# A change to a kernel

A Trainium2 kernel in raw Bass. Each change is traced through the code before it is run; then its result is given, and at the end why.

## The inputs

From the reference program:

~~~python
kernel_name = 'mk_sandwich_d1_jaxref_r4_c14b80'
_drawn_inputs = setup_inputs
def setup_inputs(seed: int=0):
    np.random.seed(seed)
    _w = jnp.asarray
    def _L0_attn_setup():
        import jax, jax.numpy as jnp
        import numpy as np
        D_MODEL = 256
        N_HEADS = 16
        HEAD_DIM = D_MODEL // N_HEADS
        MAX_LEN = 512
        BATCH = 2
        SEQ = 512
        key = jax.random.key(seed)
        ks = jax.random.split(key, 10)
        s = 1.0 / np.sqrt(D_MODEL)
        inp = {'x': jax.random.normal(ks[0], (BATCH, SEQ, D_MODEL), dtype=jnp.float32), 'Wq': jax.random.uniform(ks[1], (D_MODEL, D_MODEL), jnp.float32, -s, s), 'bq': jax.random.uniform(ks[2], (D_MODEL,), jnp.float32, -s, s), 'Wk': jax.random.uniform(ks[3], (D_MODEL, D_MODEL), jnp.float32, -s, s), 'bk': jax.random.uniform(ks[4], (D_MODEL,), jnp.float32, -s, s), 'Wv': jax.random.uniform(ks[5], (D_MODEL, D_MODEL), jnp.float32, -s, s), 'bv': jax.random.uniform(ks[6], (D_MODEL,), jnp.float32, -s, s), 'Wo': jax.random.uniform(ks[7], (D_MODEL, D_MODEL), jnp.float32, -s, s), 'bo': jax.random.uniform(ks[8], (D_MODEL,), jnp.float32, -s, s), 'rel_emb': jax.random.normal(ks[9], (MAX_LEN * 2 - 1, HEAD_DIM), dtype=jnp.float32)}
        return inp
    _L0_attn_in = _L0_attn_setup()
    def _L0_ffn_setup():
        import jax, jax.numpy as jnp
        import numpy as np
        B, S, D = (8, 1024, 256)
        E, R, K = (6, 16, 2)
        key = jax.random.key(seed)
        ks = jax.random.split(key, 9)
        sc = 0.02
        return {'x': jax.random.normal(ks[0], (B, S, D), jnp.float32), 'base_W': jax.random.normal(ks[1], (D, D), jnp.float32) * sc, 'base_b': jax.random.normal(ks[2], (D,), jnp.float32) * sc, 'shared_A': jax.random.normal(ks[3], (R, D), jnp.float32) * sc, 'shared_B': jax.random.normal(ks[4], (D, R), jnp.float32) * sc, 'routed_A': jax.random.normal(ks[5], (E, R, D), jnp.float32) * sc, 'routed_B': jax.random.normal(ks[6], (E, D, R), jnp.float32) * sc, 'router_W': jax.random.normal(ks[7], (E, D), jnp.float32) * sc, 'router_b': jax.random.normal(ks[8], (E,), jnp.float32) * sc}
    _L0_ffn_in = _L0_ffn_setup()
    _d = {'L0_attn_x': _L0_attn_in['x'], 'L0_attn_Wq': _L0_attn_in['Wq'], 'L0_attn_bq': _L0_attn_in['bq'], 'L0_attn_Wk': _L0_attn_in['Wk'], 'L0_attn_bk': _L0_attn_in['bk'], 'L0_attn_Wv': _L0_attn_in['Wv'], 'L0_attn_bv': _L0_attn_in['bv'], 'L0_attn_Wo': _L0_attn_in['Wo'], 'L0_attn_bo': _L0_attn_in['bo'], 'L0_attn_rel_emb': _L0_attn_in['rel_emb'], 'L0_ffn_base_W': _L0_ffn_in['base_W'], 'L0_ffn_base_b': _L0_ffn_in['base_b'], 'L0_ffn_shared_A': _L0_ffn_in['shared_A'], 'L0_ffn_shared_B': _L0_ffn_in['shared_B'], 'L0_ffn_routed_A': _L0_ffn_in['routed_A'], 'L0_ffn_routed_B': _L0_ffn_in['routed_B'], 'L0_ffn_router_W': _L0_ffn_in['router_W'], 'L0_ffn_router_b': _L0_ffn_in['router_b']}
    _x0 = _d['L0_attn_x']
    _d['L0_attn_x'] = jax.random.normal(jax.random.fold_in(jax.random.key(seed), 1), (16, 1024, 256), dtype=_x0.dtype)
    del _x0
    return _d
def setup_inputs(seed=0):
    import zlib
    import numpy as np
    out = dict(_drawn_inputs(seed))
    spreads = {}
    factors = {}
    for name, (base, spread) in spreads.items():
        noise = np.random.default_rng([zlib.crc32(name.encode()), seed]).standard_normal(out[name].shape)
        drawn = base * np.exp(spread * noise) if base else spread * noise
        out[name] = jnp.asarray(drawn.astype(out[name].dtype))
    for name, factor in factors.items():
        out[name] = (out[name] * factor).astype(out[name].dtype)
    return out
~~~

## The kernel

This version passes the check below. Parts that the changes do not touch are left out, as marked.

~~~python
from contextlib import ExitStack
import numpy as np
import concourse.bass as bass
from concourse import mybir
B, L, D = 16, 1024, 256
H, HD = 16, 16
MAX_LEN = 512
NREL = 2 * MAX_LEN - 1
E, R = 6, 16
P = 128
NT = B * L // P
TPB = L // P
JC = L // P
NJP = JC // 2
# ... lines 15 to 24 stand in the diff
EPS = 1e-5
NBUF = 3
def buffer(t, g):
    return (t * NG + g) % NBUF
def sandwich_kernel(nc, x, wqT, bq, wkT, bk, wvT, bv, woT, bo, relT, baseT, base_b,
                    shAT, shBT, roAT, roBT, rtT, rtb, out):
    f32, f16 = mybir.dt.float32, mybir.dt.float16
    ALU = mybir.AluOpType
    ACT = mybir.ActivationFunctionType
    AX = mybir.AxisListType
# ... lines 35 to 41 stand in the diff
            return ctx.enter_context(nc.sbuf_tensor(name, shape, dt))
        def sem(name):
            return ctx.enter_context(nc.semaphore(name))
# ... lines 45 to 53 stand in the diff
        one = sb("one", [P, 1])
        w_q = sb("w_q", [P, 2, D])
        w_k = sb("w_k", [P, 2, D])
        w_v = sb("w_v", [P, 2, D])
# ... lines 58 to 61 left out
        w_q2 = sb("w_q2", [P, 2, 2, D], f16)
        w_k2 = sb("w_k2", [P, 2, 2, D], f16)
        w_v2 = sb("w_v2", [P, 2, 2, D], f16)
        w_o2 = sb("w_o2", [P, 2, 2, D], f16)
        w_base2 = sb("w_base2", [P, 2, 2, D], f16)
        w_a2 = sb("w_a2", [P, 2, 2, NH], f16)
        w_b2 = sb("w_b2", [NA, 2, D], f16)
# ... lines 69 to 71 left out
        b_base = sb("b_base", [P, D])
        b_rt = sb("b_rt", [P, E])
        relf = sb("relf", [HD, NREL])
        tf = sb("tf", [HD, NU + 1])
# ... lines 76 to 88 stand in the diff
        parts = sb("parts", [P, NJP, H, 17])
        nmt = sb("nmt", [P, NJP, H])
        nmin = sb("nmin", [P, H])
        dm = sb("dm", [P, NJP, H])
        wst = sb("wst", [P, NJP, H])
        wp = sb("wp", [P, NJP, H, 17])
        osum = sb("osum", [P, H, 17])
        rden = sb("rden", [P, H])
        o = sb("o", [P, H, HD])
        oT = sb("oT", [P, 2, P])
        oT2 = sb("oT2", [P, 2, 2, P], f16)
# ... lines 100 to 102 left out
        xT2 = sb("xT2", [P, 2, 2, P], f16)
# ... lines 104 to 109 left out
        qkh = sb("qkh", [P, 4, P], f16)
        qkl = sb("qkl", [P, 4, P], f16)
# ... lines 112 to 121 left out
        x1T2 = sb("x1T2", [P, 2, 2, P], f16)
# ... lines 123 to 153 left out
        hT2 = sb("hT2", [NA, 2, P], f16)
        osum2 = sb("osum2", [P, 2, H, 17])
        y20 = sb("y20", [P, D])
        y2 = sb("y2", [P, D])
        y2n = sb("y2n", [P, D])
        res = sb("res", [P, D])
# ... lines 160 to 168 stand in the diff
        s_tsplit = sem("s_tsplit")
        s_tst = sem("s_tst")
        s_tws = sem("s_tws")
        s_tw = [sem(f"s_tw{j}") for j in range(NJP)]
        s_ks = [sem(f"s_ks{j}") for j in range(NJP)]
        s_vs = [sem(f"s_vs{j}") for j in range(NJP)]
        s_raw = sem("s_raw")
        s_mask = sem("s_mask")
        s_scores = sem("s_scores")
        s_rmax = sem("s_rmax")
        s_maxT = sem("s_maxT")
        s_nm = sem("s_nm")
        s_shift = sem("s_shift")
        s_exp = sem("s_exp")
        s_pv = sem("s_pv")
        s_ot = sem("s_ot")
        s_ott = sem("s_ott")
        s_part = sem("s_part")
        s_dm = sem("s_dm")
        s_wst = sem("s_wst")
        s_wp = sem("s_wp")
# ... lines 190 to 195 left out
        s_nmtp = sem("s_nmtp")
        s_nmt = sem("s_nmt")
# ... lines 198 to 211 left out
        s_hw = sem("s_hw")
        s_hTp = sem("s_hTp")
# ... lines 214 to 225 left out
        s_xT = sem("s_xT")
        s_qkp = sem("s_qkp")
        s_qkf = sem("s_qkf")
# ... lines 229 to 231 left out
        s_vf = sem("s_vf")
        s_v = sem("s_v")
        s_vst = sem("s_vst")
        s_nmr = sem("s_nmr")
# ... lines 236 to 246 left out
        def batch_of(t):
            return t // TPB
        assert (NT - 2) % NBUF == 0
        def passes(eng, tile):
            tile(-TPB, 0, att=False, proj=True, a=False, b=False)
            with eng.Fori(1, TPB) as n:
                tile(n - TPB, n, att=False, proj=True, a=False, b=False)
            tile(0, TPB, att=True, proj=True, a=False, b=False, ph=0)
            tile(1, TPB + 1, att=True, proj=True, a=True, b=False, ph=1)
            with nc.Fori(2, NT, NBUF, engines=(eng.engine,), hint_back_edge=True) as t:
                for k in range(NBUF):
                    tile(t + k, t + (k + TPB), att=True, proj=True, a=True, b=True, ph=(2 + k) % NBUF)
            tile(NT, None, att=False, proj=False, a=True, b=True, ph=NT % NBUF)
            tile(NT + 1, None, att=False, proj=False, a=False, b=True)
        @block.sync
        def _(sp):
            def const(dst, src):
                sp.dma_start(dst, src).then_inc(s_const, 16)
            def two(a):
                return a.rearrange("(c p) n -> p c n", p=P)
            sp.sem_inc(s_out, 16)
            const(relf[:, :], relT)
            for dst, src in ((w_q, wqT), (w_k, wkT), (w_v, wvT), (w_o, woT), (w_base, baseT)):
                const(dst[:, :, :], two(src))
# ... lines 271 to 278 left out
            for dst, src in ((b_v, bv), (b_o, bo), (b_base, base_b), (b_rt, rtb)):
                const(dst[:, :], src.rearrange("(a n) -> a n", a=1).to_broadcast((P, src.shape[0])))
            const(xin[:, :], x[0:P, :])
            assert N_CONST == 16 * 20
            sp.wait_ge(s_xn, 1)
            sp.dma_start(xin[:, :], x[P:2 * P, :]).then_inc(s_x, 16)
            sp.wait_ge(s_tsplit, 2)
# ... lines 286 to 315 stand in the diff
                sp.dma_start(vs[:, 2 * jp:2 * jp + 2, :, :].rearrange("p c h d -> p c (h d)"),
                             src.rearrange("c p f -> p c f")).then_inc(s_vs[jp], 16)
            def after(sem, value):
                sp.wait_ge(sem, value)
                sp.sem_inc(s_step, 1)
            def tile(b, it, att, proj, a, bb, new=False, last=False, end=False, wrap=False, first=False):
                t = b * TPB + it
                n = t + TPB
                if att:
                    if not first:
                        after(s_scores, t * NG)
                        load_window(it, NJP - 1)
                        if new:
                            after(s_qkst, n * 64)
                            load_keys(b, NJP - 1)
                    after(s_mask, t * NI + NI)
                    if last:
# ... lines 333 to 335 left out
                if a:
                    after(s_x1, t - 1)
                    row = (t - 1) * P
                    sp.dma_start(xr[:, :], x[row:row + P, :] if isinstance(row, int)
                                 else x[bass.ds(row, P), :]).then_inc(s_xr, 16)
                if new:
                    after(s_pv, t * NJP)
                    after(s_vst, n * 16)
                    load_values(b, NJP - 1)
                if att and not end:
                    nit = 0 if last else it + 1
                    after(s_scores, t * NG + NI)
                    load_window(nit, 0)
                    if last:
                        load_keys(b + 1, 0)
                if proj:
                    after(s_xn, n + 2)
                    row = it * P if wrap else (n + 2) * P
                    sp.dma_start(xin[:, :], x[row:row + P, :] if isinstance(row, int)
                                 else x[bass.ds(row, P), :]).then_inc(s_x, 16)
                if last and not end:
                    after(s_pv, t * NJP + 1)
                    load_values(b + 1, 0)
                if att and not end:
                    after(s_scores, t * NG + 2 * NI)
# ... lines 361 to 363 left out
                if proj:
                    after(s_qks, n + 1)
                    for part, src in ((0, qkh), (1, qkl)):
                        for sel in range(2):
                            dst = qk_s[part, sel, b + 1].rearrange("(c p) t -> p c t", p=P)
                            sp.dma_start(dst[:, :, it * P:it * P + P] if isinstance(it, int)
                                         else dst[:, :, bass.ds(it * P, P)],
                                         src[:, 2 * sel:2 * sel + 2, :]).then_inc(s_qkst, 16)
# ... lines 372 to 379 left out
                if proj:
                    after(s_v, n + 1)
                    dst = v_s[n] if isinstance(n, int) else v_s[bass.ds(n, 1)].rearrange("a p f -> (a p) f")
                    sp.dma_start(dst, vpad[:, :, :].rearrange("p h d -> p (h d)")).then_inc(s_vst, 16)
# ... lines 384 to 386 left out
                if bb:
                    after(s_res, t - 1)
                    row = (t - 2) * P
                    sp.dma_start(out[row:row + P, :] if isinstance(row, int)
                                 else out[bass.ds(row, P), :], res[:, :]).then_inc(s_out, 16)
            tile(-1, 0, False, True, False, False)
            with sp.Fori(1, TPB) as it:
                tile(-1, it, False, True, False, False)
            for jp in range(NJP):
                load_window(0, jp)
            sp.wait_ge(s_qkst, TPB * 64)
            load_raw(0, 0)
            load_keys(0, 0)
            sp.wait_ge(s_vst, TPB * 16)
            load_values(0, 0)
            for jp in range(1, NJP):
# ... lines 403 to 406 left out
            with sp.Fori(2, TPB - 1) as it:
                tile(0, it, True, True, True, True)
            tile(0, TPB - 1, True, True, True, True, last=True)
            def batch(b, wrap=False, turn=False, end=False):
                tile(b, 0, True, True, True, True, new=True, wrap=wrap)
                with sp.Fori(1, TPB - 1 - turn) as it:
# ... lines 413 to 415 left out
                tile(b, TPB - 1, True, True, True, True, last=True, end=end, wrap=wrap or turn)
            with sp.Fori(1, B - 2) as b:
# ... lines 418 to 422 left out
            sp.wait_ge(s_out, NT * 16 + 16)
            sp.wait_ge(s_x, (NT + TPB + 1) * 16)
            sp.wait_ge(s_qkst, (NT + TPB) * 64)
            sp.wait_ge(s_vst, (NT + TPB) * 16)
        @block.gpsimd
        def _(pool):
            g = nc.gpsimd
            g.memset(ident[:, :], 1.0)
# ... lines 431 to 446 stand in the diff
                                channel_multiplier=mult)
# ... lines 448 to 475 stand in the diff
                return g.tensor_tensor(dst[:, :], ve[:, :], mhalf[:, :], ALU.pow)
            def split(two, whole, inc):
                g.tensor_tensor(two[0], whole, ones_like(whole), ALU.mult)
                pool.drain()
                g.tensor_tensor(two[1], whole, two[0], ALU.subtract).then_inc(inc, 1)
            def ones_like(x):
                return one[0:x.shape[0], :].to_broadcast(tuple(x.shape))
            def flat(x):
                return x.rearrange("p c i -> p (c i)")
            def tile(t, n, att, proj, a, b, ph=None):
                if att:
                    if isinstance(t, int) and t == 0:
                        pool.wait_ge(s_raw, 96)
                        for i in range(NI - 1):
                            mask(i)
                    pool.wait_ge(s_scores, t * NG)
                    mask(NI - 1)
# ... lines 493 to 496 left out
                if proj:
                    pool.wait_ge(s_xT, n + 1)
# ... lines 499 to 501 left out
                if a:
                    pool.wait_ge(s_wst, t)
                    pool.wait_ge(s_part, t * NJP)
                    g.tensor_tensor(wp[:, :, :, :].rearrange("p j h d -> p (j h) d"),
                                    parts[:, :, :, :].rearrange("p j h d -> p (j h) d"),
                                    wst[:, :, :].rearrange("p j (h a) -> p (j h) a", a=1)
                                    .to_broadcast((P, NJP * H, 17)), ALU.mult).then_inc(s_wp, 1)
                    pool.drain()
# ... lines 510 to 513 left out
                    pool.drain()
                    g.tensor_tensor(osum[:, :, :].rearrange("p h d -> p (h d)"), o2[:, 0:n2 // 2],
                                    o2[:, n2 // 2:n2], ALU.add).then_inc(s_osum, 1)
                if proj:
                    pool.wait_ge(s_qkf, n + 1)
                    g.tensor_tensor(qkb[:, :, :], qkf[:, :, :],
                                    b_qk[:, :].rearrange("p (e a) -> p e a", a=1).to_broadcast((P, 4, P)), ALU.add)
                    pool.drain()
# ... lines 522 to 526 left out
                if proj:
                    pool.wait_ge(s_vst, n * 16)
                    pool.wait_ge(s_vf, n + 1)
                    g.tensor_tensor(vpad[:, :, 0:HD], vf[:, :].rearrange("p (h d) -> p h d", d=HD),
                                    b_v[:, :].rearrange("p (h d) -> p h d", d=HD), ALU.add).then_inc(s_v, 1)
# ... lines 532 to 550 left out
                if att:
                    pool.wait_ge(s_raw, t * 96 + 192)
                    pool.wait_ge(s_scores, t * NG + NG - NI + 1)
# ... lines 554 to 557 left out
                if att:
                    for i in range(1, NI - 1):
                        pool.wait_ge(s_scores, t * NG + NG - NI + i + 1)
# ... lines 561 to 568 left out
        @block.tensor
        def _(pe):
            mm = nc.tensor.matmul
# ... lines 572 to 603 stand in the diff
                    for c in range(2):
                        for q in range(4):
                            h = 4 * col + q
                            last = mm(pw[32 * q:32 * q + 32, col * P:(col + 1) * P], vs[:, 2 * jp + c, h, :],
                                      prob[:, jp % 2, c, h, :], start=(c == 0), stop=(c == 1))
                return last
            def transpose_parts(stage):
                pe.wait_ge(s_ot, stage + 1)
                for col in range(4):
                    last = nc.tensor.transpose(pw[:, col * P:(col + 1) * P], ot[:, col, :], ident[:, :])
                last.then_inc(s_ott, 1)
            def transpose2(dst, src):
                for c in range(2):
                    last = nc.tensor.transpose(dst[:, c * P:(c + 1) * P], src[:, c * P:(c + 1) * P],
                                               ident[:, :])
                return last
            def product(dst, *pairs):
                steps = [(lhs(i), rhs(j)) for lhs, rhs in pairs for i, j in ((0, 0), (0, 1), (1, 0))]
                for m, (lhs, rhs) in enumerate(steps):
                    last = mm(dst, lhs, rhs, start=(m == 0), stop=(m == len(steps) - 1))
# ... lines 624 to 636 stand in the diff
                if g == 3 and b:
# ... lines 638 to 644 stand in the diff
                if g == 11 and a:
                    pe.wait_ge(s_oT2, t)
                    product(p_t, *both(oT2, w_o2)).then_inc(s_wo, 1)
                    return s_y0, t
                if g == 10 and b:
                    pe.wait_ge(s_hw, t - 1)
                    nc.tensor.transpose(p_n[0:NA, :], hw[:, :], ident[:, :]).then_inc(s_hTp, 1)
                    return s_hT, t - 1
                if g == 12 and b:
                    pe.wait_ge(s_hT2, t - 1)
                    product(p_t, *both(x1T2, w_base2), (lambda i: hT2[:, i, :], lambda j: w_b2[:, j, :]))\
                        .then_inc(s_y2p, 1)
                    return s_y20, t - 1
# ... lines 658 to 679 stand in the diff
                    if jp == 0:
                        pe.wait_ge(s_xn, n + 1)
                        transpose2(pw[:, 0:2 * P], xn).then_inc(s_xTp, 1)
                    elif jp == 1:
                        pe.wait_ge(s_xT2, n + 1)
                        for m, w in enumerate((w_q2, w_k2)):
                            for e in range(2):
                                last = product(pw[:, (2 * m + e) * P:(2 * m + e + 1) * P],
                                               *both(w, xT2, slice(e * P, (e + 1) * P)))
                        last.then_inc(s_qkp, 1)
# ... lines 690 to 726 stand in the diff
            A = nc.scalar.activation
            act.wait_ge(s_const, N_CONST)
            act.wait_ge(s_cdve, 1)
            def copy(dst, src):
                return A(dst, src, ACT.Copy)
            def exp(g, buf, count, free):
                jp, i = divmod(g, NI)
                act.wait_ge(s_shift, count)
                if not (isinstance(free, int) and free <= 0):
                    act.wait_ge(s_pv, free)
                A(prob[:, jp % 2, :, :, i * IW:(i + 1) * IW],
# ... lines 738 to 757 stand in the diff
                        act.wait_ge(s_hp, t - 1)
                        copy(hf[:, :], p_t[:, 0:NH]).then_inc(s_hf, 1)
                    if g == 10 and b:
                        act.wait_ge(s_hTp, t - 1)
                        copy(hT[:, :], p_n[0:NA, :]).then_inc(s_hT, 1)
                    if g == 11 and a:
                        act.wait_ge(s_wo, t)
                        copy(y0[:, :], p_t).then_inc(s_y0, 1)
# ... lines 766 to 801 stand in the diff
        def _(dve):
            v = nc.vector
            def stats(st, mv, src):
                v.bn_stats(st[:, :], src)
                dve.drain()
                return v.bn_aggr(mv[:, :], st[:, :])
            def normal(dst, src, mv, rs):
                return v.tensor_scalar(dst, src, mv[:, 0:1], rs[:, 0:1], ALU.subtract, ALU.mult)
            dve.wait_ge(s_const, N_CONST)
            stats(st0, mv0, xin[:, :]).then_inc(s_mv0, 1)
            v.tensor_scalar(w_k[:, :, :], w_k[:, :, :], HD ** -0.5, None, ALU.mult)
            v.tensor_scalar(b_qk[:, 2:4], b_qk[:, 2:4], HD ** -0.5, None, ALU.mult)
            dve.drain()
# ... lines 815 to 818 left out
            dve.drain()
# ... lines 820 to 827 left out
            v.tensor_copy(tf[:, 1 + MAX_LEN + NREL:NU + 1],
                          relf[:, NREL - 1:NREL].to_broadcast((HD, NU - MAX_LEN - NREL)))
            dve.drain()
            v.tensor_copy(th[:, :], tf[:, :]).then_inc(s_tsplit, 1)
# ... lines 832 to 837 stand in the diff
                                axis=AX.X, op=ALU.max, apply_transpose=True).then_inc(s_rmax, 1)
# ... lines 839 to 852 stand in the diff
                    dve.drain()
                    v.tensor_tensor(dm[:, :, :], nmin[:, :].rearrange("p (a h) -> p a h", a=1)
                                    .to_broadcast((P, NJP, H)), nmt[:, :, :], ALU.subtract).then_inc(s_dm, 1)
                if g == 2 and proj:
                    dve.wait_ge(s_x, (n + 1) * 16)
                    stats(st0, mv0, xin[:, :]).then_inc(s_mv0, 1)
                if g == 3 and proj:
# ... lines 860 to 862 left out
                if g == 4 and b:
                    dve.wait_ge(s_hf, t - 1)
                    v.tensor_tensor(lg[:, :], hf[:, NA:NH], b_rt[:, :], ALU.add)
                    dve.drain()
                    v.tensor_reduce(nlm[:, :], lg[:, :], axis=AX.X, op=ALU.max, negate=True).then_inc(s_lg, 1)
                if g == 5 and b:
                    dve.wait_ge(s_eg, t - 1)
                    v.reciprocal(rg[:, :], gsum[:, :])
                    dve.drain()
                    v.tensor_scalar(gate[:, :], eg[:, :], rg[:, 0:1], None, ALU.mult)
                    ge = gate[:, :].rearrange("p (e a) -> p e a", a=1).to_broadcast((P, E, E))
                    gf = gate[:, :].rearrange("p (a f) -> p a f", a=1).to_broadcast((P, E, E))
                    dve.drain()
                    v.tensor_tensor(ceq[:, :, :], gf, ge, ALU.is_equal)
                    v.tensor_tensor(cgt[:, :, :], gf, ge, ALU.is_gt)
                if g == 6 and b:
                    dve.drain()
                    v.tensor_tensor(ceqt[:, :, :], ceq[:, :, :], tri[:, :, :], ALU.mult)
                    dve.drain()
# ... lines 882 to 888 stand in the diff
                    v.tensor_tensor(o[:, :, :], osum[:, :, 0:HD], rden[:, :].rearrange("p (h a) -> p h a", a=1)
                                    .to_broadcast((P, H, HD)), ALU.mult).then_inc(s_o, 1)
                if g == 7 and b:
                    dve.drain()
                    v.scalar_tensor_tensor(out=sw[:, :], in0=rank[:, :], scalar=2.0, in1=gate[:, :],
                                           op0=ALU.is_lt, op1=ALU.mult)
                    v.tensor_copy(hw[:, 0:R], hf[:, 0:R])
                if g == 8 and b:
                    dve.drain()
                    v.tensor_reduce(ssum[:, :], sw[:, :], axis=AX.X, op=ALU.add)
                    dve.drain()
                    v.tensor_scalar(ssume[:, :], ssum[:, :], 1e-6, None, ALU.add)
                if g == 9 and b:
                    dve.drain()
                    v.reciprocal(rss[:, :], ssume[:, :])
                    dve.drain()
                    v.tensor_scalar(swn[:, :], sw[:, :], rss[:, 0:1], None, ALU.mult)
                    dve.drain()
                    v.tensor_tensor(hw[:, R:NA].rearrange("p (e r) -> p e r", r=R),
                                    hf[:, R:NA].rearrange("p (e r) -> p e r", r=R),
                                    swn[:, :].rearrange("p (e a) -> p e a", a=1).to_broadcast((P, E, R)),
                                    ALU.mult).then_inc(s_hw, 1)
# ... lines 911 to 924 left out
                    normal(y2n[:, :], y2[:, :], mv3, rs3).then_inc(s_y2n, 1)
                if g == 15 and a:
                    dve.wait_ge(s_rs2, t)
# ... lines 928 to 937 stand in the diff
    import concourse.bacc as bacc
    from concourse.bass_utils import run_bass_kernel_spmd
    def a(name):
        return np.asarray(inputs[name])
    laid = {
        "x": a("L0_attn_x").reshape(B * L, D),
# ... lines 944 to 956 left out
    for name, array in laid.items():
        arrays[name] = np.ascontiguousarray(array)
        aps[name] = nc.dram_tensor(name, arrays[name].shape, mybir.dt.from_np(arrays[name].dtype),
                                   kind="ExternalInput").ap()
    out = nc.dram_tensor("out", (B * L, D), mybir.dt.float32, kind="ExternalOutput").ap()
    sandwich_kernel(nc, out=out, **aps)
    r = run_bass_kernel_spmd(nc, [arrays], core_ids=[0])
    return r.results[0]["out"].reshape(B, L, D)
~~~

## The check

Each version is built for the chip and then run in the instruction-level simulator with its race detector on. The run must end, and the outputs must be finite and agree with the reference within bounds. A version can fail by a data race, a semaphore race, a deadlock, NaN or inf, wrong values, a read of memory that it has not written, or a refusal by the build. The simulator fills memory that was never written with NaN and refuses most reads of bytes that still belong to an earlier tile.

## Change 1, to the kernel above

~~~diff
--- before.py
+++ after.py
@@ -15,10 +15,12 @@
 IW = 32
 NI = P // IW
 NG = NJP * NI
-ROWS = 96
+HALF = 64
+ROWS = HALF + 3 * HD
+LAG = 2
 SPLIT = (0, 0, 1)
 SPLIT_ST = (0, 1, 0)
-TWC = 3 * P
+TWC = 2 * P
 NU = 2 * L
 NA = R + E * R
 NH = NA + E
@@ -35,7 +37,7 @@
     qk_s = nc.dram_tensor("qk_s", (2, 2, B + 1, D, L), f16, kind="Internal").ap()
     v_s = nc.dram_tensor("v_s", ((B + 1) * TPB, P, H * 32), f32, kind="Internal").ap()
     t_s = nc.dram_tensor("t_s", (2, HD, NU + 1), f16, kind="Internal").ap()
-    tw_s = nc.dram_tensor("tw_s", (ROWS, NU), f16, kind="Internal").ap()
+    tw_s = nc.dram_tensor("tw_s", (3 * HD, NU), f16, kind="Internal").ap()
     ctx = ExitStack()
     with ctx:
         def sb(name, shape, dt=f32):
@@ -45,9 +47,7 @@
         ident = sb("ident", [P, P])
         ident16 = sb("ident16", [P, P], f16)
         pick = sb("pick", [P, H // 2, P], f16)
-        mask_h = sb("mask_h", [H, 2, IW], f16)
-        mask_q = sb("mask_q", [ROWS, H, IW], f16)
-        mask_r = sb("mask_r", [ROWS, H, IW], f16)
+        mask_h = sb("mask_h", [P, 2, IW], f16)
         tri = sb("tri", [P, E, E])
         mhalf = sb("mhalf", [P, 1])
         eps = sb("eps", [P, 1])
@@ -76,13 +76,13 @@
         th = sb("th", [HD, NU + 1], f16)
         tl = sb("tl", [HD, NU + 1], f16)
         tw = sb("tw", [ROWS, NJP, TWC], f16)
-        ks = sb("ks", [ROWS, H // 2, L], f16)
+        ks = sb("ks", [ROWS, H, NJP, P], f16)
         vs = sb("vs", [P, JC, H, 32])
         raw = sb("raw", [ROWS, H, P], f16)
-        qm = sb("qm", [ROWS, NI, H, IW], f16)
-        rm = sb("rm", [ROWS, NI, IW // 2, H, 2], f16)
+        qc = sb("qc", [ROWS, NI, H, IW], f16)
+        qr = sb("qr", [ROWS, NI, IW, H], f16)
         prob = sb("prob", [P, 2, 2, H, P])
-        r1 = sb("r1", [P, H + P], f16)
+        r1 = sb("r1", [P, 3 * H], f16)
         nm = sb("nm", [P, 2, P], f16)
         nmm = sb("nmm", [P, 2, IW], f16)
         ot = sb("ot", [P, 4, P])
@@ -160,9 +160,10 @@
         sc = ctx.enter_context(nc.psum_tensor("sc", [P, 6, 512], f32))
         pw = ctx.enter_context(nc.psum_tensor("pw", [P, 512], f32))
         pm = ctx.enter_context(nc.psum_tensor("pm", [P, 512], f32))
-        p_max = pm[:, 0:2 * P]
+        p_max = pm[0:3 * 32, 0:2 * P]
         p_n = pm[:, 2 * P:3 * P]
         p_t = pm[:, 2 * P:4 * P]
+        p_nm = pm[:, 4 * P - H:4 * P]
         s_const = sem("s_const")
         s_cpool = sem("s_cpool")
         s_cdve = sem("s_cdve")
@@ -286,30 +287,30 @@
             sp.dma_start(t_s[0], th[:, :]).then_inc(s_tst, 16)
             sp.dma_start(t_s[1], tl[:, :]).then_inc(s_tst, 16)
             sp.wait_ge(s_tst, 32)
-            for s in range(2):
-                for k, part in enumerate(SPLIT_ST):
-                    r = (3 * s + k) * HD
-                    sp.dma_start(tw_s[r:r + HD, :], t_s[part, :, 1 - s:1 - s + NU]).then_inc(s_tws, 16)
-            sp.wait_ge(s_tws, 6 * 16)
+            for k, part in enumerate(SPLIT_ST):
+                sp.dma_start(tw_s[k * HD:(k + 1) * HD, :], t_s[part, :, 1:1 + NU]).then_inc(s_tws, 16)
+            sp.wait_ge(s_tws, 3 * 16)
             def load_window(it, jp):
                 u = (TPB - 1) * P - it * P + 2 * P * jp
-                sp.dma_start(tw[:, jp, :], tw_s[:, bass.ds(u, TWC)] if not isinstance(u, int)
-                             else tw_s[:, u:u + TWC]).then_inc(s_tw[jp], 16)
+                for c in range(2):
+                    v = u + c * P
+                    sp.dma_start(tw[c * HALF:c * HALF + 3 * HD, jp, :],
+                                 tw_s[:, bass.ds(v, TWC)] if not isinstance(v, int)
+                                 else tw_s[:, v:v + TWC]).then_inc(s_tw[jp], 16)
             def load_raw(b, it):
-                for s in range(2):
+                for c in range(2):
                     for k, part in enumerate(SPLIT):
-                        r = (3 * s + k) * HD
+                        r = c * HALF + k * HD
                         src = qk_s[part, 0, b].rearrange("(h d) t -> d h t", d=HD)
                         sp.dma_start(raw[r:r + HD, :, :], src[:, :, it * P:it * P + P] if isinstance(it, int)
                                      else src[:, :, bass.ds(it * P, P)]).then_inc(s_raw, 16)
             def load_keys(b, jp):
-                for s in range(2):
+                for c in range(2):
                     for k, part in enumerate(SPLIT_ST):
-                        r = (3 * s + k) * HD
-                        src = qk_s[part, 1, b].rearrange("(h s d) t -> s d h t", s=2, d=HD)
-                        j = 2 * P * jp
-                        sp.dma_start(ks[r:r + HD, :, j:j + 2 * P], src[s, :, :, j:j + 2 * P])\
-                          .then_inc(s_ks[jp], 16)
+                        r = c * HALF + k * HD
+                        src = qk_s[part, 1, b].rearrange("(h d) t -> d h t", d=HD)
+                        j = (2 * jp + c) * P
+                        sp.dma_start(ks[r:r + HD, :, jp, :], src[:, :, j:j + P]).then_inc(s_ks[jp], 16)
             def load_values(b, jp):
                 n = b * TPB + 2 * jp
                 src = v_s[n:n + 2] if isinstance(n, int) else v_s[bass.ds(n, 2)]
@@ -431,16 +432,15 @@
             g.memset(ident16[:, :], 1.0)
             g.memset(pick[:, :, :], 0.0)
             g.memset(mask_h[:, :, :], 1.0)
-            g.memset(mask_q[:, :, :], 1.0)
-            g.memset(mask_r[:, :, :], 1.0)
+            g.memset(raw[:, :, :], 0.0)
+            g.memset(r1[:, :], 0.0)
+            g.memset(nm[:, :, :], 0.0)
+            g.memset(nmm[:, :, :], 0.0)
             g.memset(tri[:, :, :], 1.0)
             g.memset(mhalf[:, :], -0.5)
             g.memset(eps[:, :], EPS)
             g.memset(one[:, :], 1.0)
             g.memset(vpad[:, :, :], 1.0)
-            g.memset(nmm[:, :, :], 0.0)
-            g.memset(nm[:, :, :], 0.0)
-            g.memset(r1[:, :], 0.0)
             pool.drain()
             def keep(v, op, base, pattern, mult):
                 g.affine_select(out=v, in_=v, compare_op=op, fill=0.0, base=base, pattern=pattern,
@@ -448,28 +448,24 @@
             keep(ident[:, :], ALU.is_equal, 0, [[-1, P]], 1)
             keep(ident16[:, :], ALU.is_equal, 0, [[-1, P]], 1)
             half_h = H // 2
-            for h0 in (0, half_h):
+            for h0 in (0, half_h, HALF, HALF + half_h):
                 g.affine_select(out=pick[:, :, :], in_=pick[:, :, :], compare_op=ALU.not_equal, fill=1.0,
                                 base=-h0, pattern=[[-1, half_h], [0, P]], channel_multiplier=1)
                 pool.drain()
-            keep(mask_h[:, 0, :], ALU.is_ge, half_h - 1, [[0, IW]], -1)
-            keep(mask_h[:, 1, :], ALU.is_ge, -half_h, [[0, IW]], 1)
-            half = ROWS // 2
-            q4 = mask_q[:, :, :].rearrange("p (h s) i -> p h s i", s=2)
-            r4 = mask_r[:, :, :].rearrange("p h (i s) -> p h i s", s=2)
-            keep(q4[:, :, 0, :], ALU.is_ge, half - 1, [[0, H // 2], [0, IW]], -1)
-            keep(q4[:, :, 1, :], ALU.is_ge, -half, [[0, H // 2], [0, IW]], 1)
-            keep(r4[:, :, :, 0], ALU.is_ge, half - 1, [[0, H], [0, IW // 2]], -1)
-            keep(r4[:, :, :, 1], ALU.is_ge, -half, [[0, H], [0, IW // 2]], 1)
+            for r in (0, HALF):
+                m = mask_h[r:r + HALF, :, :]
+                keep(m[:, 0, :], ALU.is_ge, half_h - 1, [[0, IW]], -1)
+                keep(m[:, 1, :], ALU.is_ge, H - 1, [[0, IW]], -1)
+                pool.drain()
+                keep(m[:, 1, :], ALU.is_ge, -half_h, [[0, IW]], 1)
+                pool.drain()
             keep(tri[:, :, :], ALU.is_gt, 0, [[1, E], [-1, E]], 0)
             pool.drain().then_inc(s_cpool, 1)
             def mask(i):
                 src = raw[:, :, i * IW:(i + 1) * IW]
-                g.tensor_tensor(qm[:, i, :, :], src, mask_q[:, :, :], ALU.mult)
-                g.tensor_tensor(rm[:, i, :, :, :].rearrange("p i h s -> p h i s"),
-                                src.rearrange("p h (i s) -> p h i s", s=2),
-                                mask_r[:, :, :].rearrange("p h (i s) -> p h i s", s=2),
-                                ALU.mult).then_inc(s_mask, 1)
+                g.tensor_tensor(qc[:, i, :, :], src, one[0:ROWS, :].rearrange("p (a b) -> p a b", a=1)
+                                .to_broadcast((ROWS, H, IW)), ALU.mult)
+                g.tensor_copy(qr[:, i, :, :].rearrange("p i h -> p h i"), src).then_inc(s_mask, 1)
             def rstd(dst, mv, ve):
                 g.tensor_tensor(ve[:, :], mv[:, 1:2], eps[:, :], ALU.add)
                 pool.drain()
@@ -572,32 +568,38 @@
             pe.wait_ge(s_const, N_CONST)
             pe.wait_ge(s_cpool, 1)
             pe.wait_ge(s_cdve, 1)
-            def scores(g, c, buf):
+            def content(g, buf):
                 jp, i = divmod(g, NI)
-                bank = sc[:, 2 * buf + c, :]
-                out3 = bank.rearrange("p (h i) -> p h i", i=IW)
-                j = (2 * jp + c) * P
-                for h in range(H // 2):
-                    last = mm(bank[:, 2 * h * IW:(2 * h + 2) * IW], ks[:, h, j:j + P],
-                              qm[:, i, 2 * h:2 * h + 2, :].rearrange("p h i -> p (h i)"),
-                              start=(h == 0), stop=False, skip_group_check=True)
-                for k in range(IW // 2):
-                    u = P - 1 - (i * IW + 2 * k) + c * P
-                    last = mm(out3[:, :, 2 * k:2 * k + 2], tw[:, jp, u:u + P], rm[:, i, k, :, :],
-                              start=False, stop=False, skip_group_check=True)
+                for h in range(H):
+                    for c in range(2):
+                        r = slice(c * HALF, c * HALF + 3 * HD)
+                        mm(sc[:, 2 * buf + c, h * IW:(h + 1) * IW], ks[r, h, jp, :], qc[r, i, h, :],
+                           start=(h == 0), stop=False, skip_group_check=True)
+            def rel(g, buf):
+                jp, i = divmod(g, NI)
+                for k in range(IW):
+                    u = P - 1 - (i * IW + k)
+                    for c in range(2):
+                        r = slice(c * HALF, c * HALF + 3 * HD)
+                        last = mm(sc[:, 2 * buf + c, :].rearrange("p (h i) -> p h i", i=IW)[:, :, k],
+                                  tw[r, jp, u:u + P], qr[r, i, k, :],
+                                  start=False, stop=False, skip_group_check=True)
                 return last
             def transpose_max(g_count):
                 pe.wait_ge(s_rmax, g_count)
                 for c in range(2):
-                    last = mm(p_max[:, c * P:(c + 1) * P], r1[:, c * H:c * H + P], ident16[:, :], start=True, stop=True)
+                    for r in (0, HALF):
+                        last = mm(p_max[r:r + 32, c * P:(c + 1) * P], r1[:, c * H:c * H + 32], ident16[:, :],
+                                  start=True, stop=True)
                 last.then_inc(s_maxT, 1)
             def shift(buf, g_count):
                 pe.wait_ge(s_nm, g_count)
-                for c in range(2):
-                    pairs = sc[:, 2 * buf + c, :].rearrange("p (s h i) -> p s h i", s=2, i=IW)
-                    for h in range(H // 2):
-                        last = mm(pairs[:, :, h, :], pick[:, h, :], nmm[:, :, :],
-                                  start=False, stop=True, skip_group_check=True)
+                for h in range(H // 2):
+                    for c in range(2):
+                        r = slice(c * HALF, (c + 1) * HALF)
+                        pairs = sc[:, 2 * buf + c, :].rearrange("p (s h i) -> p s h i", s=2, i=IW)
+                        last = mm(pairs[:, :, h, :], pick[r, h, :], nmm[r, :, :],
+                                  start=False, stop=(h == H // 2 - 1), skip_group_check=True)
                 last.then_inc(s_shift, 1)
             def pv(jp, half):
                 for col in (2 * half, 2 * half + 1):
@@ -624,13 +626,8 @@
                 return last
             def both(lhs, rhs, cols=slice(None)):
                 return [(lambda i, c=c: lhs[:, i, c, cols], lambda j, c=c: rhs[:, j, c, :]) for c in range(2)]
-            def mixed(t, g, att, a, b):
-                jp, k = divmod(g, NI)
-                if k == 1 and (a if jp == 0 else att):
-                    mm(p_n[:, 0:H], nm[:, (jp - 1) % 2, :], ident16[:, 0:H], start=True, stop=True)\
-                        .then_inc(s_nmtp, 1)
-                    return s_nmt, t * NJP + jp
-                if g == 0 and b:
+            def mixed(t, g, a, b):
+                if g == 1 and b:
                     pe.wait_ge(s_xn1, t - 1)
                     transpose2(p_t, xn1).then_inc(s_x1Tp, 1)
                     return s_x1T, t - 1
@@ -638,7 +635,7 @@
                     pe.wait_ge(s_x1T2, t - 1)
                     product(p_t[:, 0:NH], *both(x1T2, w_a2)).then_inc(s_hp, 1)
                     return s_hf, t - 1
-                if g == 8 and a:
+                if g == 9 and a:
                     pe.wait_ge(s_o, t)
                     transpose2(p_t, o[:, :, :].rearrange("p h d -> p (h d)")).then_inc(s_oTp, 1)
                     return s_oT, t
@@ -658,22 +655,10 @@
                 return None
             def wide(t, n, g, att, proj, a):
                 jp, k = divmod(g, NI)
-                if k and (a if jp == 0 else att):
-                    pj = (jp - 1) % NJP
-                    if k == 1:
-                        pe.wait_ge(s_exp, t * NG + g - 1)
-                        pe.wait_ge(s_vs[pj], batch_of(t - 1 if jp == 0 else t) * 16 + 16)
-                        if proj and jp < 3:
-                            pe.wait_ge((s_xT, s_qkf, s_vf)[jp], n + 1)
-                        else:
-                            pe.wait_ge(s_part, t * NJP + jp - 1)
-                        pv(pj, 0)
-                    elif k == 2:
-                        pv(pj, 1).then_inc(s_pv, 1)
-                    else:
-                        transpose_parts(t * NJP + jp - 1)
-                if k == 0 and jp < 3 and proj:
-                    if a if jp == 0 else att:
+                if k == 0 and (a if jp < 2 else att):
+                    transpose_parts(t * NJP + jp - 2)
+                if k == 1 and jp < 3 and proj:
+                    if a if jp < 2 else att:
                         pe.wait_ge(s_part, t * NJP + jp - 1)
                     elif jp == 0:
                         pe.wait_ge(s_vf, n)
@@ -690,37 +675,53 @@
                     else:
                         pe.wait_ge(s_qkf, n + 1)
                         product(pw[:, 0:D], *both(xT2, w_v2)).then_inc(s_vp, 1)
+                if k >= 2 and (a if jp == 0 else att):
+                    pj = (jp - 1) % NJP
+                    if k == 2:
+                        pe.wait_ge(s_exp, t * NG + NI * jp)
+                        pe.wait_ge(s_vs[pj], batch_of(t - 1 if jp == 0 else t) * 16 + 16)
+                        if proj and jp < 3:
+                            pe.wait_ge((s_xT, s_qkf, s_vf)[jp], n + 1)
+                        else:
+                            pe.wait_ge(s_part, t * NJP + jp - 1)
+                        pv(pj, 0)
+                    else:
+                        pv(pj, 1).then_inc(s_pv, 1)
             def tile(t, n, att, proj, a, b, ph=None):
                 read = None
                 for g in range(NG):
                     jp, k = divmod(g, NI)
-                    old = a if g == 0 else att
+                    old = a if g < LAG else att
+                    count = t * NG + g - LAG + 1
+                    if read is not None:
+                        pe.wait_ge(*read)
+                    if k == 3 and (a if jp == 0 else att):
+                        pe.wait_ge(s_nmt, t * NJP + jp)
+                    if old:
+                        transpose_max(count)
+                    wide(t, n, g, att, proj, a)
+                    if old:
+                        pe.wait_ge(s_nmr, count)
+                    if k == 2 and (a if jp == 0 else att):
+                        for q in range(4):
+                            last = mm(p_nm[32 * q:32 * q + 32, :], nm[:, (jp - 1) % 2, 32 * q:32 * q + 32],
+                                      ident16[:, 0:H], start=True, stop=True)
+                        last.then_inc(s_nmtp, 1)
+                    read = mixed(t, g, a, b)
                     if att:
                         if k == 0:
-                            pe.wait_ge(s_tw[jp], t * 16 + 16)
+                            pe.wait_ge(s_tw[jp], t * 32 + 32)
                             pe.wait_ge(s_ks[jp], batch_of(t) * 96 + 96)
                         if jp == 0:
                             pe.wait_ge(s_mask, t * NI + k + 1)
                         free = t * NG + g - NBUF + 1
                         if not (isinstance(free, int) and free <= 0):
                             pe.wait_ge(s_exp, free)
-                        scores(g, 0, buffer(ph, g))
-                    if read is not None:
-                        pe.wait_ge(*read)
+                        content(g, buffer(ph, g))
                     if old:
-                        transpose_max(t * NG + g)
+                        shift(buffer(ph, g - LAG), count)
                     if att:
-                        scores(g, 1, buffer(ph, g)).then_inc(s_scores, 1)
-                    wide_first = k == 1 or g in (0, 8)
-                    if wide_first:
-                        wide(t, n, g, att, proj, a)
-                    if old:
-                        pe.wait_ge(s_nmr, t * NG + g)
-                    read = mixed(t, g, att, a, b)
-                    if not wide_first:
-                        wide(t, n, g, att, proj, a)
-                    if old:
-                        shift(buffer(ph, g - 1), t * NG + g)
+                        rel(g, buffer(ph, g)).then_inc(s_scores, 1)
             passes(pe, tile)
         @block.scalar
         def _(act):
@@ -738,20 +739,27 @@
                   sc[:, 2 * buf:2 * buf + 2, :].rearrange("p c (h i) -> p c h i", i=IW),
                   ACT.Exp).then_inc(s_exp, 1)
             def before(g, t, ph):
-                pg = (g - 1) % NG
-                exp(pg, buffer(ph, g - 1), t * NG + g, (t - 1 if g == 0 else t) * NJP + pg // NI - 1)
+                pg = (g - LAG) % NG
+                exp(pg, buffer(ph, g - LAG), t * NG + g - LAG + 1,
+                    (t - 1 if g < LAG else t) * NJP + pg // NI - 1)
             def tile(t, n, att, proj, a, b, ph=None):
                 for g in range(NG):
                     jp, k = divmod(g, NI)
                     stage = t * NJP + jp - 1
                     pj = (jp - 1) % NJP
                     old = a if jp == 0 else att
-                    if k == 1 and old:
+                    if k == 2 and old:
                         act.wait_ge(s_nmtp, stage + 1)
                         if jp == 1 and a:
                             act.wait_ge(s_dm, t)
-                        copy(nmt[:, pj, :], p_n[:, 0:H]).then_inc(s_nmt, 1)
-                    if g == 0 and b:
+                        copy(nmt[:, pj, :], p_nm).then_inc(s_nmt, 1)
+                    if k == 0 and (a if jp < 2 else att):
+                        act.wait_ge(s_ott, stage)
+                        if jp == 2 and a:
+                            act.wait_ge(s_wp, t)
+                        copy(parts[:, (jp - 2) % NJP, :, :],
+                             pw[:, :].rearrange("p (h d) -> p h d", d=32)[:, :, 0:17]).then_inc(s_part, 1)
+                    if g == 1 and b:
                         act.wait_ge(s_x1Tp, t - 1)
                         copy(x1T[:, :, :].rearrange("p c i -> p (c i)"), p_t).then_inc(s_x1T, 1)
                     if g == 3 and b:
@@ -766,36 +774,30 @@
                     if g == 12 and b:
                         act.wait_ge(s_y2p, t - 1)
                         copy(y20[:, :], p_t).then_inc(s_y20, 1)
-                    if g == 2 and a:
+                    if g == 4 and a:
                         act.wait_ge(s_dm, t)
                         A(wst[:, :, :], dm[:, :, :], ACT.Exp).then_inc(s_wst, 1)
                     if g == 5 and b:
                         act.wait_ge(s_lg, t - 1)
                         A(eg[:, :], lg[:, :], ACT.Exp, bias=nlm[:, 0:1], accum_out=gsum[:, :]).then_inc(s_eg, 1)
-                    if k == 2 and old:
+                    if k == 3 and old:
                         act.wait_ge(s_pv, stage + 1)
                         copy(ot[:, :, :].rearrange("p c i -> p (c i)"), pw[:, :]).then_inc(s_ot, 1)
-                    if k == 3 and old:
-                        act.wait_ge(s_ott, stage + 1)
-                        if jp == 1 and a:
-                            act.wait_ge(s_wp, t)
-                        copy(parts[:, pj, :, :],
-                             pw[:, :].rearrange("p (h d) -> p h d", d=32)[:, :, 0:17]).then_inc(s_part, 1)
-                    if g == 0 and proj:
+                    if g == 1 and proj:
                         act.wait_ge(s_xTp, n + 1)
                         copy(xT[:, :, :].rearrange("p c i -> p (c i)"), pw[:, 0:2 * P]).then_inc(s_xT, 1)
-                    if g == 4 and proj:
+                    if g == 5 and proj:
                         act.wait_ge(s_qkp, n + 1)
                         act.wait_ge(s_qks, n)
                         copy(qkf[:, :, :].rearrange("p e i -> p (e i)"), pw[:, :]).then_inc(s_qkf, 1)
-                    if g == 8 and proj:
+                    if g == 9 and proj:
                         act.wait_ge(s_vp, n + 1)
                         act.wait_ge(s_v, n)
                         copy(vf[:, :], pw[:, 0:D]).then_inc(s_vf, 1)
-                    if g == 8 and a:
+                    if g == 9 and a:
                         act.wait_ge(s_oTp, t)
                         copy(oT[:, :, :].rearrange("p c i -> p (c i)"), p_t).then_inc(s_oT, 1)
-                    if a if g == 0 else att:
+                    if a if g < LAG else att:
                         before(g, t, ph)
             passes(act, tile)
         @block.vector
@@ -832,6 +834,7 @@
             dve.drain()
             v.tensor_tensor(tl[:, :], tf[:, :], th[:, :], ALU.subtract).then_inc(s_tsplit, 1)
             dve.wait_ge(s_cpool, 1)
+            v.memset(p_max, 0.0)
             def maxima(buf, count):
                 dve.wait_ge(s_scores, count)
                 v.tensor_reduce(r1[:, 0:2 * H], sc[:, 2 * buf:2 * buf + 2, :].rearrange("p c (h i) -> p (c h) i", i=IW),
@@ -839,14 +842,14 @@
             def spread(g, count):
                 jp, i = divmod(g, NI)
                 dve.wait_ge(s_maxT, count)
-                part = nm[0:H, jp % 2, i * IW:(i + 1) * IW]
-                v.tensor_reduce(part, p_max[0:H, :].rearrange("h (q i) -> h i q", i=IW), axis=AX.X, op=ALU.max,
+                part = nm[0:3 * 32, jp % 2, i * IW:(i + 1) * IW]
+                v.tensor_reduce(part, p_max.rearrange("h (q i) -> h i q", i=IW), axis=AX.X, op=ALU.max,
                                 negate=True).then_inc(s_nmr, 1)
                 dve.drain()
-                v.tensor_tensor(nmm[0:H, :, :], part.rearrange("h (a i) -> h a i", a=1)
-                                .to_broadcast((H, 2, IW)), mask_h[:, :, :], ALU.mult).then_inc(s_nm, 1)
+                v.tensor_tensor(nmm[0:3 * 32, :, :], part.rearrange("h (a i) -> h a i", a=1)
+                                .to_broadcast((3 * 32, 2, IW)), mask_h[0:3 * 32, :, :], ALU.mult).then_inc(s_nm, 1)
             def side(g, t, n, proj, a, b):
-                if g == 1 and a:
+                if g == 3 and a:
                     dve.wait_ge(s_nmt, t * NJP)
                     v.tensor_reduce(nmin[:, :], nmt[:, :, :].rearrange("p j h -> p h j"), axis=AX.X,
                                     op=ALU.min)
@@ -882,7 +885,7 @@
                     v.tensor_tensor(cadd[:, :, :], cgt[:, :, :], ceqt[:, :, :], ALU.add)
                     dve.drain()
                     v.tensor_reduce(rank[:, :], cadd[:, :, :], axis=AX.X, op=ALU.add)
-                if g == 7 and a:
+                if g == 8 and a:
                     dve.wait_ge(s_osum, t)
                     v.reciprocal(rden[:, :], osum[:, :, 16])
                     dve.drain()
@@ -928,10 +931,10 @@
                     normal(xn1[:, :], x1[:, :], mv2, rs2).then_inc(s_xn1, 1)
             def tile(t, n, att, proj, a, b, ph=None):
                 for g in range(NG):
-                    if a if g == 0 else att:
-                        spread((g - 1) % NG, t * NG + g)
-                    if att:
-                        maxima(buffer(ph, g), t * NG + g + 1)
+                    if a if g < LAG else att:
+                        spread((g - LAG) % NG, t * NG + g - LAG + 1)
+                    if a if g < LAG - 1 else att:
+                        maxima(buffer(ph, g - LAG + 1), t * NG + g - LAG + 2)
                     side(g, t, n, proj, a, b)
             passes(dve, tile)
 def kernel(**inputs):
~~~

### Trace

1. The hunks, in order.
- Constants: `HALF` = 64, `ROWS` = 112, `LAG` = 2, `TWC` = 256. `tw_s` has 48 rows.
- Buffers: `mask_h` on 128 partitions, `mask_q` and `mask_r` gone, `ks` [112,16,4,128], `qc` and `qr` replace `qm` and `rm`, `r1` [128,48].
- PSUM: `p_max` on partitions 0..95, new `p_nm` = `pm[:, 496:512]`, inside `p_t` (256..511).
- Sync: 3 DMAs on `s_tws`, 2 per window on `s_tw`, rows at `c*64 + k*16`.
- Pool: memset of `raw`, `pick` rows 64..79, `mask_h` per half, new `mask`.
- PE: `content` and `rel` on two row tiles, `transpose_max`, `shift`, reordered `mixed`, `wide`, `tile`.
- ACT: copies move to other `g`; `before` lags by 2.
- DVE: `v.memset(p_max, 0.0)`, `spread` over 96 partitions, lagged `maxima`.

2. Counts. NI = 4, NJP = 4, NG = 16. `s_tws`: 3 DMAs give 48, the wait is `3 * 16`. `s_tw`: 2 DMAs give 32 per tile, the wait is `t * 32 + 32`. `s_ks` and `s_raw` keep 6 DMAs, 96. Window at it = 0, jp = 3, c = 1: v = 896 + 768 + 128 = 1792, end 2048 = `NU`, in bounds. Within the window u + P is at most 255, under 256. The counts agree.

3. Space. Per partition `ks` stays 16 KiB (16·4·128·2 against 8·1024·2), `qc` and `qr` match `qm` and `rm` at 4 KiB each, `tw`, `r1` and the masks shrink. No growth.

4. Who writes the new bytes? `mask` reads `raw` rows 0..111; the DMAs write 0..47 and 64..111, the memset covers 48..63. `content` and `rel` read only rows 0..47 and 64..111 of `ks`, `tw`, `qc`, `qr`. `r1[:, 16:48]` reaches columns 32..47, zeroed by the memset. `nmm` rows 96..127 are zero from the memset. `p_max` rows 32..63 come from the DVE memset. Every read has a writer.

5. Can the memset of `raw` overlap `load_raw(0, 0)`? The load follows `sp.wait_ge(s_qkst, TPB * 64)`; those stores follow `after(s_qks, n + 1)`, which depends on PE projections behind `pe.wait_ge(s_cpool, 1)`, raised by a Pool drain after the memset. That chain orders them.

6. Operands. Stationary and moving operands start at partition 0 or 64, outputs at 0, 32, 64, 96, as the Trainium skill, "TensorE: Matmul & The Clock Gate", requires of tile positions. Row tile c writes bank `2*buf + c` in `content`, `rel` and `shift`, so the two tiles never share a bank. `start=(h == 0)` comes once per bank. The inputs `part` and `mask_h[0:96]` both start at partition 0. All are legal as printed.

7. The added `v.memset(p_max, 0.0)`: what orders it before its users? It carries no `then_inc`, and no `dve.drain()` follows.
- PE side: `transpose_max(1)` at t = 0, g = 2 waits `s_rmax` ≥ 1, raised by `maxima`, a later DVE instruction. The Trainium skill, "PSUM — Partial Sum Buffer", calls the VectorE queue strict FIFO, and an attached increment fires on completion.
- DVE side: the first `spread` reads rows 32..63 at t = 0, g = 2. In between, `stats(st0, mv0, xin)` runs with `dve.drain()` at g = 2 of every projection tile from n = 0.
That drain ends the memset long before PE writes `pm`: the first `s_rmax` increment comes after it. Closed.

8. `p_nm` overlaps `p_t`. It is written at g = 2, 6, 10, 14. The `mixed` uses sit at g = 1, 3, 9, 10, 11, 12.
- g = 2 follows `pe.wait_ge(*read)` on `s_x1T`; g = 10 follows `s_oT`; g = 14 follows `s_y20` at g = 13.
- The write to `p_t` at g = 11 follows `pe.wait_ge(s_nmt, t * NJP + jp)` at k = 3.
The bytes are ordered.

9. Bank `pm` between ACT and DVE. The Trainium skill, "PSUM — Partial Sum Buffer", warns that two engines in one bank and quadrant collide even on reads of different columns.
- `spread(count)` reads after `s_maxT`, and PE waits `s_nmr` ≥ count before the `p_nm` matmuls and `mixed`, so ACT copies start after that read.
- The next `transpose_max` waits `read` and, at k = 3, `s_nmt`, so the next DVE read starts after the ACT copies.
- At g = 10 PE writes `p_nm`, raises `s_nmtp`, then with `b` waits `s_hw` and runs `nc.tensor.transpose(p_n[0:NA, :], hw[:, :], ident[:, :])`. Meanwhile ACT passes `act.wait_ge(s_nmtp, stage + 1)` and runs `copy(nmt[:, pj, :], p_nm)`.

10. Is that pair ordered? The transpose writes columns 256..383 of `pm` on partitions 0..111; the copy reads columns 496..511 on all partitions: the same bank and all four quadrants. Between the two PE operations stands only `s_hw` ≥ t − 1. DVE raises it in `side` at g = 9, after `spread` and `maxima` of g = 9, and it depends on `s_eg` (ACT g = 5) and nothing of ACT at g = 10. `read` is taken at the top of the next g, and `s_nmt` is waited for at g = 11 only. In the old code the `nm` matmul sat inside `mixed` and returned `s_nmt` as the sole use of its step (k = 1: g = 1, 5, 9, 13); that exclusivity is gone. At t = 2, the first tile with `b`: `s_nmtp` reaches 10, ACT reads, PE waits `s_hw` ≥ 1, which DVE already gave, and writes the bank. Nothing orders them: a PSUM bank conflict, on every tile from t = 2.

11. Remaining places.
- `pw`: k = 0 `transpose_parts` waits `s_ot`; k = 1 waits `s_part`; k = 2 waits `s_xT`/`s_qkf`/`s_vf` or `s_part`. At t = 0, jp = 2: `s_part` ≥ 1, raised at g = 8. No cycle appears.
- `sc` reuse: g = 3 waits `s_exp` ≥ 1, which follows `shift` at PE g = 2. `shift(count)` follows `s_nm`, after `maxima(count)` on DVE.
- `nm` parity: g = 6 reads half 0; the next write is `spread(8)` at g = 10, behind `s_maxT`.
- `s_dm` at DVE g = 3 follows `s_nmt` from g = 2; `wst` at ACT g = 4; `s_wp` is needed at g = 8. The Pool lines between are partly left out.
- Values: u = 127 − query within each half-window keeps the old offset.

12. Weighing. Counts, initial writes, operands and waits close. The riskiest access is the g = 10 transpose into `p_n` beside the ACT read of `p_nm`, and no printed line orders them. The bytes differ, so the outcome depends on the conflict being judged by bank and quadrant, which is the stated hardware rule. The forecast is a data race by bank conflict at t = 2.

Verdict before the run: it fails with a data race (chance of passing: 22 in 100).

### Result

The version failed with a data race.

~~~text
PsumBankConflict: PSUM bank conflict (core 0): Activation READ(pm) and the earlier PE WRITE(pm) both use PSUM bank 7, partitions 0-31, and nothing orders them: the earlier instruction is PE instruction #5587 and engine Activation is only synchronized with PE instructions through #5586.
Prior Instruction I-7901 :  PE Matmult wait:S[s_hw]>=R[PE_tmp_6614] out=[dt.float32@pm_set+256:[[512, 112], [1, 128]]] in=[dt.float32@ident_set:[[128, 128], [1, 128]], dt.float32@hw_set:[[112, 128], [1, 112]]] start_tensor_calc=True stop_tensor_calc=True is_transpose=True tile_size=(128, 128) tile_position=(0, 0)  update:S[s_hTp]++1
Current Instruction I-13660 : ACT Activation wait:S[s_nmtp]>=R[Activation_tmp_13657] out=[dt.float32@nmt_set+16:[[64, 128], [1, 16]]] in=[dt.float32@pm_set+496:[[512, 128], [1, 16]], 0, 1, 0] func=ActivationFunctionType.Copy  update:S[s_nmt]++1
~~~

## Trying a fix

Step 10 of the trace found this fault: PE #5587 is the `hw` transpose into `pm` at offset 256, and the ACT copy at offset 496 is synchronized only through #5586. A repair can complete that copy before the transpose: a wait on `s_nmt`, only where `att` holds.

~~~diff
--- before.py
+++ after.py
@@ -708,4 +708,6 @@
                                       ident16[:, 0:H], start=True, stop=True)
                         last.then_inc(s_nmtp, 1)
+                    if g == 10 and att and b:
+                        pe.wait_ge(s_nmt, t * NJP + jp)
                     read = mixed(t, g, a, b)
                     if att:
~~~

At g = 10, jp is 2 and the copy behind `s_nmtp` raises `s_nmt` to `t * NJP + 2`, so the transpose then follows the ACT read. ACT needs nothing later from PE for that copy, so no cycle arises. The guard spares the two tail tiles, where no such copy exists. No other `mixed` write shares a step with `p_nm`. The risk left is a later fault hidden in the reordered schedule. Chance of passing: 83 in 100.

The patched version passed the check.

The run confirms that the one added wait clears the reported pair and that the whole schedule completes; the patched version was not run on a chip. It cures the fault: the added wait holds PE behind ACT's copy at g = 10 of tiles with `att` and `b`, and adds nothing elsewhere. What it gives up is that PE could run on past the copy in that step. The wait could also stand in the `if g == 10 and b:` branch, with `att` passed to `mixed`.

## Why change 1 failed

The deciding rule comes from the PSUM page that step 9 cites: two engines in one bank and 32-partition quadrant collide even on disjoint columns. Before the change, the `nm` matmul was issued at k = 1 inside `mixed`, which returned `s_nmt`; PE awaited that in g = 10, after `scores(g, 0, buffer(ph, g))` and before the `hw` transpose.

A chip would be harmed: `PSUM_COLLISION`, status 1004, wrong data read when the accesses overlap.

The trace in hindsight. The forecast was right. Steps 9 and 10 decided it, naming the reported pair, its columns and the missing wait. Step 10's "on every tile from t = 2" goes too far: tiles NT and NT + 1 run without `att`, so they have no `p_nm` copy at g = 10. The message settles step 12's doubt: the checker judges by bank and partition range, not by bytes. Step 5 (the origin of `s_qks`) and step 11 (the Pool lines beside the printed `s_wp` increment) rested on left-out lines; the patched version keeps that code, which clears it in the simulator. No second fault showed.

To carry over. When a PSUM write that signals another engine's read is moved, list every access to the same bank and quadrant by any engine other than the reader that can come between the increment and the wait for the reader's completion. Disjoint columns in one bank and quadrant do not separate them.
